# A change to a kernel

A Trainium2 kernel in raw Bass. Each change is traced through the code before it is run; then its result is given, and at the end why.

## The inputs

From the reference program:

~~~python
kernel_name = 'mk_seq_preln_d2_jaxref_r4_d866c9'
~~~

The reference program's inputs, by name, type and shape:

~~~text
L0_attn_x: float32 [16, 512, 256]
L0_attn_w_qkv: float32 [256, 768]
L0_attn_b_qkv: float32 [768]
L0_attn_w_out: float32 [256, 256]
L0_attn_b_out: float32 [256]
L0_ffn_U1: float32 [256, 64]
L0_ffn_V1: float32 [64, 1024]
L0_ffn_b1: float32 [1024]
L0_ffn_U2: float32 [1024, 64]
L0_ffn_V2: float32 [64, 256]
L0_ffn_b2: float32 [256]
L1_attn_Wqkv: float32 [16, 48]
L1_attn_bqkv: float32 [48]
L1_attn_Wr: float32 [256, 256]
L1_attn_br: float32 [256]
L1_ffn_w_up: float32 [1024, 256]
L1_ffn_w_down: float32 [256, 1024]
~~~

## The kernel

This version passes the check below. Parts that the changes do not touch are left out, as marked.

~~~python
from contextlib import ExitStack
import numpy as np
import concourse.bass as bass
from concourse import mybir
F32 = mybir.dt.float32
BF16 = mybir.dt.bfloat16
ALU = mybir.AluOpType
ACT = mybir.ActivationFunctionType
AX_X = mybir.AxisListType.X
P = 128
Q_PARTS = (0, 0, 1, 0, 2, 1)
K_PARTS = (0, 1, 0, 2, 0, 1)
# ... lines 13 to 17 left out
B_IDENT, B_DENOM, B_SCORE, B_MAX1, B_EXP1, B_PICK = 0, 128, 256, 384, 512, 640
# ... lines 19 to 36 left out
        for part in range(3):
# ... lines 38 to 42 left out
    def wait_ge(self, sem, value):
        name = sem.name
        if value > self.passed.get(name, 0):
            self.e.wait_ge(sem, value)
            self.passed[name] = value
def semaphores(nc, ctx, stage, names):
    return {n: ctx.enter_context(nc.semaphore(f"{stage}_{n}")) for n in names.split()}
class Net:
    def __init__(self, nc, ctx, B, L, D):
        self.nc, self.B, self.L, self.D = nc, B, L, D
        self.T = L // P
        sb = lambda n, s, d=F32: ctx.enter_context(nc.sbuf_tensor(n, s, d))
        self.x = sb("x", [P, B * self.T, D])
        self.cf = sb("const_f_sb", [P, F_COLS])
        self.cb = sb("const_b_sb", [P, B_COLS], BF16)
# ... lines 58 to 64 left out
        self.ident = self.cf[:, F_IDENT:F_IDENT + P]
        self.ones = self.cf[:, F_ONES:F_ONES + P]
        self.ident_b = self.cb[:, B_IDENT:B_IDENT + P]
    def xb(self, b):
        return self.x[:, b * self.T:(b + 1) * self.T, :]
    def mask(self, at):
# ... lines 71 to 86 left out
H, HD = 16, 16
HALF = 8
GROUP = 4
STACK = 6 * HD
TWO_ONES = float(np.array([0x3F803F80], np.uint32).view(np.float32)[0])
# ... lines 92 to 94 left out
    for pair in range(2):
# ... lines 96 to 101 left out
UNITS = units_of_group()
N_UNITS = len(UNITS)
PAIR_UNITS = N_UNITS // 2
HALF_UNITS = 2 * N_UNITS
WHERE = {(h, ib): (u, off) for u, segs in enumerate(UNITS) for h, ib, off in segs}
ATTEND = ((3,), (2,), (1, 0))
BACK_LAG = 10
TURN_SLOT = 3
S_BUFS, INV_BUFS, PROB_BUFS = 11, 3, 13
M_BUFS = 5
STATS_AT, XN_AT, TURN_AT, SPLIT_AT, GATHER_AT, VALUES_AT, SUFFIX_AT = 0, (1, 2), (2, 3), 4, 14, (15, 16), (17, 18)
GROUP_AT, ROW_AT = (9, 13), 14
def width(segs):
    return max(off + (ib + 1) * P for _, ib, off in segs)
def m_col(h, ib):
    return (h % 2) * 4 + ib
def attended_by(n):
# ... lines 119 to 127 stand in the diff
                     ks[0:rows, s, hh, 0:w], start=(k == 0), stop=mask is None, skip_group_check=True)
        if mask is not None:
# ... lines 130 to 136 stand in the diff
            for h in range(GROUP):
# ... lines 138 to 144 stand in the diff
    order = []
    for n in range(total + HALF_UNITS):
        half, at = divmod(n, HALF_UNITS)
        if n % PAIR_UNITS == TURN_SLOT and 0 < n // PAIR_UNITS <= total // PAIR_UNITS:
            order.append(("maxima", n // PAIR_UNITS - 1))
        for k in range(2):
            if at == GROUP_AT[k] and half:
                order.append(("group", 2 * half - 2 + k))
        if half and half % 2 == 0 and ROW_AT <= at < ROW_AT + 4:
            order.append((("turned", "projected")[(at - ROW_AT) % 2], half // 2 - 1, (at - ROW_AT) // 2))
    return {use: i + 1 for i, use in enumerate(order)}
class AttentionWeights:
    def __init__(self, net, ctx, kind, args):
        self.net, self.kind, self.args = net, kind, args
        sb = lambda n, s: ctx.enter_context(net.nc.sbuf_tensor(f"{kind}_{n}", s, F32))
        D = net.D
# ... lines 161 to 166 left out
        self.sem = ctx.enter_context(net.nc.semaphore(f"{kind}_weights_loaded"))
# ... lines 168 to 192 left out
    net.x_loaded = [ctx.enter_context(nc.semaphore(f"x{b}_loaded")) for b in range(net.B)]
# ... lines 194 to 217 left out
def ratio_prep(b, what):
    order = ["x0", "x1"] + [f"{k}{m}" for m in range(2) for k in ("q", "nq", "k", "nk", "va", "vb")]
    return len(order) * b + order.index(what) + 1
def ratio_attention(net, w):
    nc, B, L, D, T = net.nc, net.B, net.L, net.D, net.T
    halves, total = 2 * B, 2 * B * HALF_UNITS
    post = post_uses(total)
    with ExitStack() as ctx:
        s = semaphores(nc, ctx, "ratio", RATIO_SEMS)
        sb = lambda n, sh, d=F32: ctx.enter_context(nc.sbuf_tensor(f"ratio_{n}", sh, d))
        qs = sb("q_stack", [P, 2, HALF, L], BF16)
        ks = sb("k_stack", [P, 2, HALF, L], BF16)
# ... lines 230 to 233 left out
        values_ones = sb("v_ones", [P, 2, T, HALF, 32])
        prob = sb("prob", [P, PROB_BUFS, L])
        o_group = sb("o_group", [P, 2, L])
        o_tok = sb("o_tok", [P, T, D])
        oT = sb("o_T", [P, 2, L // 2])
        rec = sb("rec_den", [P, T, GROUP])
        mx = sb("max_cols", [P, M_BUFS, 8])
        neg = sb("neg_max", [P, M_BUFS, 8])
        m_rest = sb("m_rest", [P, 2, 8])
        m_parts = sb("m_parts", [P, M_BUFS, 3, 8], BF16)
        mT = sb("m_T", [24, M_BUFS, P], BF16)
# ... lines 245 to 252 left out
        den_bank, dot_banks, exp_banks, o_bank, prep_bank, post_bank = bk[0], bk[1:3], bk[3:5], bk[5], bk[6], bk[7]
        sides = "qk"
        gathered = lambda half: (s[f"gathered{half % 2}"], 16 * 14 * (half // 2 + 1))
        def pe(q):
            e = q.e
            def turn_x(b, pair):
                use = ratio_prep(b, f"x{pair}")
# ... lines 260 to 276 left out
            def values(half, pair):
                b, m = divmod(half, 2)
                q.wait_ge(s["prep_read"], ratio_prep(b, f"v{'ab'[pair]}{m}") - 1)
                for tt in range(2):
                    t = 2 * pair + tt
                    for c in range(2):
                        i = e.matmul(prep_bank[:, tt * P:(tt + 1) * P], xnT[:, c, t * P:(t + 1) * P],
                                     w.w_in[:, c, 2 * D + m * P:2 * D + (m + 1) * P], start=(c == 0), stop=(c == 1))
                i.then_inc(s["prep_filled"])
# ... lines 286 to 289 left out
            def dots(n):
# ... lines 291 to 293 left out
            def shift(n):
# ... lines 295 to 318 left out
            def turn_group(g):
                q.wait_ge(s["o_group"], g + 1)
                q.wait_ge(s["post_read"], post["group", g] - 1)
                for t in range(T):
                    i = e.transpose(post_bank[:, t * P:(t + 1) * P], o_group[:, g % 2, t * P:(t + 1) * P], net.ident)
                i.then_inc(s["post_filled"])
# ... lines 325 to 379 left out
            def exponential(n):
                wd = width(UNITS[n % N_UNITS])
                q.wait_ge(s["shifted"], n + 1)
                if n >= PROB_BUFS:
                    q.wait_ge(s["attended"], attended_by(n - PROB_BUFS))
                e.activation(prob[:, n % PROB_BUFS, 0:wd], exp_banks[n % 2][:, 0:wd], ACT.Exp).then_inc(s["prob"])
# ... lines 386 to 409 left out
            def keep_row(b, pair):
                q.wait_ge(s["post_filled"], post["turned", b, pair])
                e.activation(oT[:, :, :], post_bank[:, :].rearrange("p (c t) -> p c t", c=2), ACT.Copy).then_inc(s["post_read"])
# ... lines 413 to 435 left out
        def dve(q):
# ... lines 437 to 465 left out
            def values(half, pair):
                b, m = divmod(half, 2)
                by_head = lambda a: a.rearrange("p (h d) -> p h d", h=HALF)
                q.wait_ge(w.sem, w.loaded)
                q.wait_ge(s["v_ones"], 1)
                q.wait_ge(s["prep_filled"], ratio_prep(b, f"v{'ab'[pair]}{m}"))
                q.wait_ge(s["attended"], 3 * (2 * half - 2))
                for tt in range(2):
                    i = e.tensor_tensor(values_ones[:, half % 2, 2 * pair + tt, :, 0:HD], by_head(prep_bank[:, tt * P:(tt + 1) * P]),
                                        by_head(w.bias_v[:, m * P:(m + 1) * P]), ALU.add)
                i.then_inc(s["prep_read"])
# ... lines 477 to 496 left out
                    e.tensor_scalar(neg[:, ms, :], mx[:, ms, :], -1.0, None, ALU.mult).then_inc(s["m_neg"])
# ... lines 498 to 501 left out
                    e.tensor_copy(part(0), neg[:, ms, :]).then_inc(s["m_hi"])
                if step == 2:
                    q.wait_ge(s["m_hi"], pair + 1)
                    e.tensor_tensor(m_rest[:, 0, :], neg[:, ms, :], part(0), ALU.subtract).then_inc(s["m_rest0"])
                if step == 3:
                    q.wait_ge(s["m_rest0"], pair + 1)
                    e.tensor_copy(part(1), m_rest[:, 0, :]).then_inc(s["m_mid"])
                if step == 4:
                    q.wait_ge(s["m_mid"], pair + 1)
                    e.tensor_tensor(m_rest[:, 1, :], m_rest[:, 0, :], part(1), ALU.subtract).then_inc(s["m_rest1"])
                if step == 5:
                    q.wait_ge(s["m_rest1"], pair + 1)
                    e.tensor_copy(part(2), m_rest[:, 1, :]).then_inc(s["m_lo"])
# ... lines 515 to 517 left out
                e.tensor_copy(mT[:, pair % M_BUFS, :], post_bank[0:24, 0:P // 2].bitcast(BF16)).then_inc(s["post_read"])
# ... lines 519 to 522 left out
                e.tensor_copy(o_group[:, g % 2, :], o_bank[:, :]).then_inc(s["o_group"])
            def finish_group(g):
# ... lines 525 to 536 left out
            def add_row(b, pair):
                xs = net.x[:, b * T + 2 * pair:b * T + 2 * pair + 2, :]
                q.wait_ge(s["post_filled"], post["projected", b, pair])
                q.wait_ge(s["x_bias"], b + 1)
                e.tensor_tensor(xs, post_bank[:, :].rearrange("p (t d) -> p t d", t=2), xs, ALU.add).then_inc(s["post_read"])
# ... lines 542 to 557 left out
            for n in range(total + HALF_UNITS):
                half, at = divmod(n, HALF_UNITS)
                pair, i = divmod(n, PAIR_UNITS)
                splits = 0 < pair <= total // PAIR_UNITS and i < 2
# ... lines 562 to 583 left out
                g, part = divmod(n - BACK_LAG - N_UNITS, N_UNITS)
# ... lines 585 to 614 left out
        def sp(q):
# ... lines 616 to 629 left out
            def gather(half):
                st, sem = half % 2, gathered(half)[0]
# ... lines 632 to 657 left out
        with nc.Block() as block:
# ... lines 659 to 667 left out
            @block.gpsimd
            def _(e):
                pool(Seq(e))
# ... lines 671 to 709 stand in the diff
                     for c in "qk"]
# ... lines 711 to 717 stand in the diff
            def turn_x(b, pair):
                q.wait_ge(s["xn"], 2 * b + pair + 1)
                q.wait_ge(s["prep_read"], zeroed_prep(b, f"x{pair}") - 1)
                turn_blocks(e, prep_bank, lambda t: xn[:, t % 2, :], pair, net.ident).then_inc(s["prep_filled"])
            def project(half, side):
                b, m = divmod(half, 2)
                q.wait_ge(w.sem, w.loaded)
                q.wait_ge(s["prep_read"], zeroed_prep(b, f"{sides[side]}{m}") - 1)
                e.matmul(prep_bank[:, :], w.w_in[:, side, :], xnT[:, m, :], start=True, stop=True).then_inc(s["prep_filled"])
            def values(half, pair):
                b, m = divmod(half, 2)
                q.wait_ge(s["prep_read"], zeroed_prep(b, f"v{'ab'[pair]}{m}") - 1)
                for tt in range(2):
                    t = 2 * pair + tt
                    i = e.matmul(prep_bank[:, tt * P:(tt + 1) * P], xnT[:, m, t * P:(t + 1) * P], w.w_in[:, 2, :],
                                 start=True, stop=True)
                i.then_inc(s["prep_filled"])
            def suffix_sums(b, pair):
                q.wait_ge(s["v_flat"], 4 * b + 4)
                q.wait_ge(s["prep_read"], zeroed_prep(b, f"s{pair}") - 1)
                for tt in range(2):
                    ib = 2 * pair + tt
                    for jb in range(ib, T):
                        upper = net.cf[:, F_TRI:F_TRI + P] if jb == ib else net.ones
                        i = e.matmul(prep_bank[:, tt * 256:(tt + 1) * 256], upper, v_flat[:, jb, :],
                                     start=(jb == ib), stop=(jb == T - 1))
                i.then_inc(s["prep_filled"])
# ... lines 745 to 779 stand in the diff
                q.wait_ge(s["post_read"], post["turned", b, pair] - 1)
                turn_blocks(e, post_bank, lambda t: o_tok[:, t, :], pair, net.ident).then_inc(s["post_filled"])
            def project_row(b, pair):
                q.wait_ge(s["post_read"], post["projected", b, pair] - 1)
                for tt in range(2):
                    for c in range(2):
                        i = e.matmul(post_bank[:, tt * D:(tt + 1) * D], oT[:, c, tt * P:(tt + 1) * P],
                                     w.w_o[:, c, :], start=(c == 0), stop=(c == 1))
                i.then_inc(s["post_filled"])
            def prepare(half, at):
                b, m = divmod(half, 2)
                if m == 0 and at in TURN_AT:
# ... lines 792 to 824 stand in the diff
                cols = slice(b * T, (b + 1) * T)
                q.wait_ge(s["bn_aggr"], b + 1)
                e.activation(net.rstd[:, cols], net.mean_var[:, cols, 1], ACT.Ln, bias=net.eps_ln[:, :]).then_inc(s["log_var"])
                q.wait_ge(s["log_var"], b + 1)
                e.activation(net.rstd[:, cols], net.rstd[:, cols], ACT.Exp, scale=-0.5).then_inc(s["rstd"])
            def keep_x(b, pair):
                q.wait_ge(s["prep_filled"], zeroed_prep(b, f"x{pair}"))
                e.activation(xnT[:, :, pair * 256:(pair + 1) * 256],
                             prep_bank[:, :].rearrange("p (c t) -> p c t", c=2), ACT.Copy).then_inc(s["prep_read"])
            def split(half, side):
                b, m = divmod(half, 2)
                q.wait_ge(w.sem, w.loaded)
                q.wait_ge(s["prep_filled"], zeroed_prep(b, f"{sides[side]}{m}"))
                q.wait_ge(s[f"parts_{sides[side]}"], 16 * half)
                e.activation(parts[:, side, 0, :], prep_bank[:, :], ACT.Identity, bias=w.bias_qk[:, side:side + 1]).then_inc(s["hi"])
            def keep_suffix(b, pair):
                q.wait_ge(s["prep_filled"], zeroed_prep(b, f"s{pair}"))
                q.wait_ge(s["masked_part"], 4 * (b - 1))
# ... lines 843 to 863 stand in the diff
            def prepare(half, at):
                b, m = divmod(half, 2)
                if m == 0 and at == STATS_AT:
                    root(b)
                if m == 0 and at in TURN_AT:
# ... lines 869 to 890 stand in the diff
            e = q.e
            def normal(b, pair):
                q.wait_ge(s["rstd"], b + 1)
                q.wait_ge(s["bn_aggr"], b + 1)
                q.wait_ge(s["prep_filled"], zeroed_prep(b, "x0") if pair else zeroed_prep(b - 1, "x1") if b else 0)
                for tt in range(2):
                    t = b * T + 2 * pair + tt
                    i = e.tensor_scalar(xn[:, tt, :], net.x[:, t, :], net.mean_var[:, t, 0:1],
                                        net.rstd[:, t:t + 1], ALU.subtract, ALU.mult)
# ... lines 900 to 909 left out
            def values(half, pair):
                b, m = divmod(half, 2)
                q.wait_ge(w.sem, w.loaded)
                q.wait_ge(s["v_ones"], 1)
                q.wait_ge(s["prep_filled"], zeroed_prep(b, f"v{'ab'[pair]}{m}"))
                q.wait_ge(s["attended"], 3 * (2 * half - 2))
                q.wait_ge(s["v_flat"], 2 * (half - 2) + pair + 1)
                for tt in range(2):
                    i = e.tensor_tensor(values_ones[:, half % 2, 2 * pair + tt, :, 0:HD], by_head(prep_bank[:, tt * P:(tt + 1) * P]),
                                        by_head(w.bias_v[:, m * P:(m + 1) * P]), ALU.add)
                i.then_inc(s["prep_read"])
# ... lines 921 to 959 stand in the diff
                out = o_tok[:, :, gb * 64:(gb + 1) * 64].rearrange("p t (h d) -> p t h d", h=GROUP)
                sums, cnt = num[:, g % 2, :, :, :], c_cnt[:, g % 2, :, :]
                q.wait_ge(s["post_filled"], post["group", g])
                q.wait_ge(s["masked_part"], g + 1)
                q.wait_ge(s["o_tok"], g)
                e.tensor_tensor(rec[:, :, :], view[:, :, :, HD], cnt, ALU.add).then_inc(s["den_sum"])
                e.tensor_tensor(sums, view[:, :, :, 0:HD], sums, ALU.add).then_inc(s["post_read"])
                q.wait_ge(s["den_sum"], g + 1)
                e.reciprocal(rec[:, :, :], rec[:, :, :]).then_inc(s["rec_den"])
                q.wait_ge(s["rec_den"], g + 1)
                q.wait_ge(s["post_read"], post["group", g])
                if b:
                    q.wait_ge(s["post_filled"], post["turned", b - 1, 1])
                e.tensor_tensor(out, sums, rec[:, :, :].unsqueeze(3).to_broadcast([P, T, GROUP, HD]), ALU.mult).then_inc(s["o_tok"])
            def add_row(b, pair):
                xs = net.x[:, b * T + 2 * pair:b * T + 2 * pair + 2, :]
                q.wait_ge(s["post_filled"], post["projected", b, pair])
                q.wait_ge(s["x_bias"], b + 1)
                e.tensor_tensor(xs, post_bank[:, :].rearrange("p (t d) -> p t d", t=2), xs, ALU.add).then_inc(s["post_read"])
            def prepare(half, at):
                b, m = divmod(half, 2)
                if m == 0 and at == STATS_AT:
                    net.row_stats(q, b, net.stats_in, s["bn_stats"], s["bn_aggr"])
                if m == 0 and at in XN_AT:
# ... lines 984 to 1014 stand in the diff
            e = q.e
            def split(half, side):
                q.wait_ge(s["mid"], 2 * half + side + 1)
                e.tensor_tensor(parts[:, side, 2, :], rest[:, :], parts[:, side, 1, :], ALU.subtract).then_inc(s["lo"])
            def flat_values(half, pair):
                b, m = divmod(half, 2)
                q.wait_ge(s["prep_read"], zeroed_prep(b, f"v{'ab'[pair]}{m}"))
                q.wait_ge(s["prep_filled"], zeroed_prep(b - 1, "s1") if b else 0)
                for tt in range(2):
                    t = 2 * pair + tt
                    i = e.tensor_copy(by_head(v_flat[:, t, m * P:(m + 1) * P]), values_ones[:, half % 2, t, :, 0:HD])
                i.then_inc(s["v_flat"])
            def masked_part(g):
                b, gb = divmod(g, 4)
                q.wait_ge(s["c_masked"], 2 * g + 2)
# ... lines 1030 to 1061 stand in the diff
            e = q.e
            def send_parts(half, side):
                q.wait_ge(s["lo"], 2 * half + side + 1)
                q.wait_ge(s["hi"], 2 * half + side + 1)
                if half >= 2:
                    q.wait_ge(*gathered(half - 2))
# ... lines 1068 to 1094 stand in the diff
                sp(Seq(e))
            @block.scalar
            def _(e):
# ... lines 1098 to 1116 left out
        self.net, self.args = net, args
        sb = lambda n, s: ctx.enter_context(net.nc.sbuf_tensor(f"ternary_{n}", s, F32))
        self.up = sb("w_up_T", [P, 2, F])
        self.down = sb("w_down_T", [P, FC, net.D])
def lowrank_feed_forward(net, args, ternary, zeroed):
    nc, B, L, D, T = net.nc, net.B, net.L, net.D, net.T
    n_slots = B * FC
    PREP_AT = {"xa": 1, "xb": 2, "rank": 3}
    W_FIRST, TURNS = 17, 16
# ... lines 1126 to 1130 left out
    order = [(0, "xa"), (0, "xb"), (0, "rank")]
    for n in range(n_slots):
        b, f = divmod(n, FC)
        for what, at in PREP_AT.items():
# ... lines 1135 to 1141 left out
    prep = {use: i + 1 for i, use in enumerate(order)}
    post = lambda b, pair: 2 * b + pair + 1
    with ExitStack() as ctx:
        sb = lambda n, s, d=F32: ctx.enter_context(nc.sbuf_tensor(n, s, d))
# ... lines 1146 to 1148 left out
        scale = sb("lowrank_x_scale", [P, B * T])
# ... lines 1150 to 1166 left out
        h_banks, prep_bank, post_bank, down_banks = bk[0:2], bk[2], bk[3], bk[4:8]
# ... lines 1168 to 1305 left out
                e.tensor_tensor(xs, post_bank[:, :].rearrange("p (t d) -> p t d", t=2), xs, ALU.add).then_inc(s["post_read"])
# ... lines 1307 to 1326 left out
                e.tensor_tensor(net.xb(b), net.xb(b), b2[:, :].unsqueeze(1).to_broadcast([P, T, D]), ALU.add).then_inc(s["x_bias"])
# ... lines 1328 to 1383 left out
    nc, B, L, D, T = net.nc, net.B, net.L, net.D, net.T
    n_slots = B * FC
    with ExitStack() as ctx:
        sb = lambda n, s, d=F32: ctx.enter_context(nc.sbuf_tensor(f"ternary_{n}", s, d))
        s = semaphores(nc, ctx, "ternary", """std scale rms xn turned xnT up gelu h_squared h_summed down h_rows h_rms
            h_rms_eps h_scale x_added stored""")
        scale = sb("x_scale", [P, B * T])
# ... lines 1391 to 1395 left out
        total = sb("square_sum", [P, 2, L])
        hs = sb("h_scale", [P, 2, T])
        bk = net.banks
        h_banks, prep_bank, post_bank, down_banks = bk[0:2], bk[2], bk[3], bk[4:8]
# ... lines 1400 to 1507 left out
            e.tensor_tensor(scale[:, :], scale[:, :], rms[:, :], ALU.mult).then_inc(s["scale"])
# ... lines 1509 to 1555 left out
def two_layer_kernel(nc, a, out):
    B, L, D = a["L0_attn_x"].shape
    with ExitStack() as ctx:
        net = Net(nc, ctx, B, L, D)
# ... lines 1560 to 1589 left out
~~~

## The check

Each version is built for the chip and then run in the instruction-level simulator with its race detector on. The run must end, and the outputs must be finite and agree with the reference within bounds. A version can fail by a data race, a semaphore race, a deadlock, NaN or inf, wrong values, a read of memory that it has not written, or a refusal by the build. The simulator fills memory that was never written with NaN and refuses most reads of bytes that still belong to an earlier tile.

## Change 1, to the kernel above

~~~diff
--- before.py
+++ after.py
@@ -119,9 +119,9 @@
     g, u = divmod(n, N_UNITS)
     part = max(k for k, blocks in enumerate(ATTEND) for _, ib, _ in UNITS[u] if ib in blocks)
     return 3 * g + part + 1
-def product(e, net, n, bank, qs, ks, rows, mask):
+def product(e, net, n, bank, qs, ks, rows, mask, stacks=2):
     g, u = divmod(n, N_UNITS)
-    s = (g // 2) % 2
+    s = (g // 2) % stacks
     for k, (h, ib, off) in enumerate(UNITS[u]):
         w, hh = (ib + 1) * P, (g % 2) * GROUP + h
         i = e.matmul(bank[:, off:off + w], qs[0:rows, s, hh, ib * P:(ib + 1) * P],
@@ -130,7 +130,7 @@
             i = e.matmul(bank[:, off + w - P:off + w], net.ident_b, net.mask(mask),
                          start=False, stop=True, skip_group_check=True)
     return i
-def attend(e, g, part, o_bank, values_ones, prob):
+def attend(e, g, part, o_bank, values_ones, prob, bufs=PROB_BUFS):
     vs, base = (g // 2) % 2, g * N_UNITS
     for ib in ATTEND[part]:
         for jb in range(ib + 1):
@@ -138,7 +138,7 @@
                 u, off = WHERE[h, ib]
                 i = e.matmul(o_bank[32 * h:32 * h + 32, ib * P:(ib + 1) * P],
                              values_ones[:, vs, jb, (g % 2) * GROUP + h, :],
-                             prob[:, (base + u) % PROB_BUFS, off + jb * P:off + (jb + 1) * P],
+                             prob[:, (base + u) % bufs, off + jb * P:off + (jb + 1) * P],
                              start=(jb == 0), stop=(jb == ib), skip_group_check=True)
     return i
 def post_uses(total):
@@ -671,39 +671,82 @@
             @block.tensor
             def _(e):
                 pe(Seq(e))
+ZEROED_LAG = 16
+FOLD_PROBS = 11
+STACKS, FOLDS, TURNED = 3, 8, 3
+FOLD_ROWS = 3
+F_GATHER_AT = 10
+GROUPS_FROM, ROWS_FROM = ZEROED_LAG + N_UNITS + 5, ZEROED_LAG + 4 * N_UNITS + 7
+def group_at(n, groups):
+    g, at = divmod(n - GROUPS_FROM, N_UNITS)
+    return g if at == 0 and 0 <= g < groups else None
+def row_at(n, rows):
+    b, at = divmod(n - ROWS_FROM, 2 * HALF_UNITS)
+    return (b, at) if at < 4 and 0 <= b < rows else (None, None)
+def fold_uses(total):
+    order = []
+    for n in range(total + 3 * HALF_UNITS):
+        if n % PAIR_UNITS == TURN_SLOT and 0 < n // PAIR_UNITS <= total // PAIR_UNITS:
+            order.append(("maxima", n // PAIR_UNITS - 1))
+        if group_at(n, total // N_UNITS) is not None:
+            order.append(("group", group_at(n, total // N_UNITS)))
+        b, at = row_at(n, total // HALF_UNITS // 2)
+        if b is not None:
+            order.append((("turned", "projected")[at % 2], b, at // 2))
+    return {use: i + 1 for i, use in enumerate(order)}
 ZEROED_SEMS = """bn_stats bn_aggr out_stats out_aggr log_var rstd xn prep_filled prep_read hi mid lo
-    parts_q parts_k gathered0 gathered1 v_ones v_flat dots maxima m_neg c_masked m_hi m_rest0 m_mid m_rest1 m_lo
-    post_filled post_read shifted prob attended o_group masked_part den_sum rec_den o_tok x_bias"""
-def zeroed_prep(b, what):
-    order = ["x0", "x1"] + [f"{k}{m}" for m in range(2) for k in ("q", "k", "va", "vb")] + ["s0", "s1"]
-    return len(order) * b + order.index(what) + 1
+    parts_q parts_k gathered0 gathered1 gathered2 v_ones v_flat k_ones dots maxima m_zero m_neg c_masked m_hi m_rest m_mid m_lo
+    m_folded0 m_folded1 m_folded2 m_folded3 post_filled post_read shifted prob attended o_group masked_part den_sum rec_den o_tok x_bias"""
+OWN_VALUES_AT, OWN_SUFFIX_AT = (0, 1), (7, 8)
+def zeroed_prep_uses(B):
+    order = []
+    def ahead(half, at):
+        b, m = divmod(half, 2)
+        if m == 0 and at in TURN_AT:
+            order.append((b, f"x{TURN_AT.index(at)}"))
+        if SPLIT_AT <= at < SPLIT_AT + 2:
+            order.append((b, f"{'qk'[at - SPLIT_AT]}{m}"))
+    for at in range(HALF_UNITS):
+        ahead(0, at)
+    for n in range(2 * B * HALF_UNITS):
+        half, at = divmod(n, HALF_UNITS)
+        b, m = divmod(half, 2)
+        if half + 1 < 2 * B:
+            ahead(half + 1, at)
+        if at in OWN_VALUES_AT:
+            order.append((b, f"v{'ab'[OWN_VALUES_AT.index(at)]}{m}"))
+        if m and at in OWN_SUFFIX_AT:
+            order.append((b, f"s{OWN_SUFFIX_AT.index(at)}"))
+    return {use: i + 1 for i, use in enumerate(order)}
 def zeroed_attention(net, w):
     nc, B, L, D, T = net.nc, net.B, net.L, net.D, net.T
     halves, total = 2 * B, 2 * B * HALF_UNITS
-    post = post_uses(total)
+    post = fold_uses(total)
+    prep = zeroed_prep_uses(B)
+    zeroed_prep = lambda b, what: prep[b, what]
     with ExitStack() as ctx:
         s = semaphores(nc, ctx, "zeroed", ZEROED_SEMS)
         sb = lambda n, sh, d=F32: ctx.enter_context(nc.sbuf_tensor(f"zeroed_{n}", sh, d))
-        qs = sb("q_stack", [P, 2, HALF, L], BF16)
-        ks = sb("k_stack", [P, 2, HALF, L], BF16)
+        qs = sb("q_stack", [P, STACKS, HALF, L], BF16)
+        ks = sb("k_stack", [P, STACKS, HALF, L], BF16)
         xnT = sb("xn_T", [P, 2, L])
         xn = sb("xn", [P, 2, D])
         parts = sb("parts", [P, 2, 3, L], BF16)
         rest = sb("rest", [P, L])
         values_ones = sb("v_ones", [P, 2, T, HALF, 32])
-        prob = sb("prob", [P, PROB_BUFS, L])
-        o_group = sb("o_group", [P, 2, L])
+        prob = sb("prob", [P, FOLD_PROBS, L])
+        o_group = sb("o_group", [P, L])
         o_tok = sb("o_tok", [P, T, D])
         oT = sb("o_T", [P, 2, L // 2])
         rec = sb("rec_den", [P, T, GROUP])
-        mx = sb("max_cols", [P, M_BUFS, 8])
-        neg = sb("neg_max", [P, M_BUFS, 8])
-        m_rest = sb("m_rest", [P, 2, 8])
-        m_parts = sb("m_parts", [P, M_BUFS, 3, 8], BF16)
-        mT = sb("m_T", [24, M_BUFS, P], BF16)
+        mx = sb("max_cols", [P, FOLDS, 8])
+        neg = sb("neg_max", [P, FOLDS, 8])
+        m_rest = sb("m_rest", [P, 8])
+        m_parts = sb("m_parts", [P, TURNED, P], BF16)
+        mT = sb("m_T", [8 * FOLD_ROWS, TURNED, P], BF16)
         v_flat = sb("v_flat", [P, T, D])
         suffix = sb("v_suffix", [P, 2, T, D])
-        c_masked = sb("c_masked", [P, M_BUFS, 8])
+        c_masked = sb("c_masked", [P, FOLDS, 8])
         num = sb("numer", [P, 2, T, GROUP, HD])
         c_cnt = sb("c_count", [P, 2, T, GROUP])
         part_dram = [[nc.dram_tensor(f"zeroed_parts_{c}{i}", [3, P, L], BF16, kind="Internal").ap() for i in range(2)]
@@ -711,7 +754,8 @@
         bk = net.banks
         dot_banks, exp_banks, o_bank, prep_bank, post_bank = bk[0:3], bk[3:5], bk[5], bk[6], bk[7]
         sides = "qk"
-        gathered = lambda half: (s[f"gathered{half % 2}"], 16 * 12 * (half // 2 + 1))
+        gathered = lambda half: (s[f"gathered{half % STACKS}"], 16 * 12 * (half // STACKS + 1))
+        folded = lambda pair: (s[f"m_folded{pair % 4}"], 16 * FOLD_ROWS * (pair // 4 + 1))
         by_head = lambda a: a.rearrange("p (h d) -> p h d", h=HALF)
         def pe(q):
             e = q.e
@@ -745,35 +789,31 @@
             def dots(n):
                 q.wait_ge(*gathered(n // HALF_UNITS))
                 q.wait_ge(s["maxima"], n - 2)
-                product(e, net, n, dot_banks[n % 3], qs, ks, STACK, B_MAX1).then_inc(s["dots"])
+                product(e, net, n, dot_banks[n % 3], qs, ks, STACK, B_MAX1, STACKS).then_inc(s["dots"])
             def shift(n):
                 g, u = divmod(n, N_UNITS)
-                pair, bank, st = n // PAIR_UNITS, exp_banks[n % 2], (g // 2) % 2
-                q.wait_ge(s["post_read"], post["maxima", pair])
+                pair, bank, st = n // PAIR_UNITS, exp_banks[n % 2], (g // 2) % STACKS
+                q.wait_ge(*folded(pair))
                 q.wait_ge(s["prob"], n - 1)
                 first = True
                 for h, ib, off in UNITS[u]:
-                    wd, hh, c = (ib + 1) * P, (g % 2) * GROUP + h, m_col(h, ib)
+                    wd, hh = (ib + 1) * P, (g % 2) * GROUP + h
                     for jb in range(ib + 1):
-                        e.matmul(bank[:, off + jb * P:off + (jb + 1) * P], ks[0:STACK, st, hh, jb * P:(jb + 1) * P],
-                                 qs[0:STACK, st, hh, ib * P:(ib + 1) * P], start=first, stop=False, skip_group_check=True)
+                        e.matmul(bank[:, off + jb * P:off + (jb + 1) * P], ks[0:STACK + FOLD_ROWS, st, hh, jb * P:(jb + 1) * P],
+                                 qs[0:STACK + FOLD_ROWS, st, hh, ib * P:(ib + 1) * P], start=first, stop=False, skip_group_check=True)
                         first = False
-                    e.matmul(bank[:, off:off + wd], net.cb[0:24, B_PICK + c * P:B_PICK + (c + 1) * P],
-                             mT[:, pair % M_BUFS, :].unsqueeze(1).to_broadcast([24, ib + 1, P]),
-                             start=False, stop=False, skip_group_check=True)
                     i = e.matmul(bank[:, off + wd - P:off + wd], net.ident_b, net.mask(B_EXP1),
                                  start=False, stop=True, skip_group_check=True)
                 i.then_inc(s["shifted"])
             def turn_maxima(pair):
                 q.wait_ge(s["m_lo"], pair + 1)
                 q.wait_ge(s["post_read"], post["maxima", pair] - 1)
-                e.transpose(post_bank[0:24, 0:P // 2].bitcast(BF16),
-                            m_parts[:, pair % M_BUFS, :, :].rearrange("p r c -> p (r c)"), net.ident_b).then_inc(s["post_filled"])
+                e.transpose(post_bank[:, 0:P // 2].bitcast(BF16), m_parts[:, pair % TURNED, :], net.ident_b).then_inc(s["post_filled"])
             def turn_group(g):
                 q.wait_ge(s["o_group"], g + 1)
                 q.wait_ge(s["post_read"], post["group", g] - 1)
                 for t in range(T):
-                    i = e.transpose(post_bank[:, t * P:(t + 1) * P], o_group[:, g % 2, t * P:(t + 1) * P], net.ident)
+                    i = e.transpose(post_bank[:, t * P:(t + 1) * P], o_group[:, t * P:(t + 1) * P], net.ident)
                 i.then_inc(s["post_filled"])
             def turn_row(b, pair):
                 q.wait_ge(s["o_tok"], 4 * b + 4)
@@ -792,33 +832,37 @@
                     turn_x(b, TURN_AT.index(at))
                 if SPLIT_AT <= at < SPLIT_AT + 2:
                     project(half, at - SPLIT_AT)
-                if at in VALUES_AT:
-                    values(half, VALUES_AT.index(at))
-                if m == 1 and at in SUFFIX_AT:
-                    suffix_sums(b, SUFFIX_AT.index(at))
+            def prepare_own(half, at):
+                if at in OWN_VALUES_AT:
+                    values(half, OWN_VALUES_AT.index(at))
+                if half % 2 and at in OWN_SUFFIX_AT:
+                    suffix_sums(half // 2, OWN_SUFFIX_AT.index(at))
             for at in range(HALF_UNITS):
                 prepare(0, at)
-            for n in range(total + HALF_UNITS):
+            for n in range(total + 3 * HALF_UNITS):
                 half, at = divmod(n, HALF_UNITS)
                 if n < total:
                     dots(n)
                 if half + 1 < halves:
                     prepare(half + 1, at)
+                if half < halves:
+                    prepare_own(half, at)
                 if n % PAIR_UNITS == TURN_SLOT and 0 < n // PAIR_UNITS <= total // PAIR_UNITS:
                     turn_maxima(n // PAIR_UNITS - 1)
-                if half and at in GROUP_AT:
-                    turn_group(2 * half - 2 + GROUP_AT.index(at))
-                if half and half % 2 == 0 and ROW_AT <= at < ROW_AT + 4:
-                    pair, projected = divmod(at - ROW_AT, 2)
-                    (project_row if projected else turn_row)(half // 2 - 1, pair)
-                if 0 <= n - BACK_LAG < total:
-                    shift(n - BACK_LAG)
-                g, part = divmod(n - BACK_LAG - N_UNITS, N_UNITS)
+                g = group_at(n, total // N_UNITS)
+                if g is not None:
+                    turn_group(g)
+                b, step = row_at(n, B)
+                if b is not None:
+                    (project_row if step % 2 else turn_row)(b, step // 2)
+                if 0 <= n - ZEROED_LAG < total:
+                    shift(n - ZEROED_LAG)
+                g, part = divmod(n - ZEROED_LAG - N_UNITS, N_UNITS)
                 if 0 <= g < total // N_UNITS and part < len(ATTEND):
                     q.wait_ge(s["prob"], (g + 1) * N_UNITS)
                     q.wait_ge(s["prep_read"], zeroed_prep(g // 4, f"vb{g // 2 % 2}"))
                     q.wait_ge(s["o_group"], g)
-                    attend(e, g, part, o_bank, values_ones, prob).then_inc(s["attended"])
+                    attend(e, g, part, o_bank, values_ones, prob, FOLD_PROBS).then_inc(s["attended"])
         def act(q):
             e = q.e
             def root(b):
@@ -843,21 +887,21 @@
                 e.activation(suffix[:, b % 2, 2 * pair:2 * pair + 2, :], prep_bank[:, :].rearrange("p (t d) -> p t d", t=2),
                              ACT.Copy).then_inc(s["prep_read"])
             def masked_weight(pair):
-                ms = pair % M_BUFS
+                ms = pair % FOLDS
                 q.wait_ge(s["m_neg"], pair + 1)
-                q.wait_ge(s["masked_part"], (pair - M_BUFS) // 2 + 1)
+                q.wait_ge(s["masked_part"], (pair - FOLDS) // 2 + 1)
                 e.activation(c_masked[:, ms, :], neg[:, ms, :], ACT.Exp, scale=0.25).then_inc(s["c_masked"])
             def exponential(n):
                 wd = width(UNITS[n % N_UNITS])
                 q.wait_ge(s["shifted"], n + 1)
-                if n >= PROB_BUFS:
-                    q.wait_ge(s["attended"], attended_by(n - PROB_BUFS))
-                e.activation(prob[:, n % PROB_BUFS, 0:wd], exp_banks[n % 2][:, 0:wd], ACT.Exp, scale=0.25).then_inc(s["prob"])
+                if n >= FOLD_PROBS:
+                    q.wait_ge(s["attended"], attended_by(n - FOLD_PROBS))
+                e.activation(prob[:, n % FOLD_PROBS, 0:wd], exp_banks[n % 2][:, 0:wd], ACT.Exp, scale=0.25).then_inc(s["prob"])
             def keep_group(g):
                 q.wait_ge(s["attended"], 3 * g + 3)
-                if g >= 2:
-                    q.wait_ge(s["post_filled"], post["group", g - 2])
-                e.activation(o_group[:, g % 2, :], o_bank[:, :], ACT.Copy).then_inc(s["o_group"])
+                if g:
+                    q.wait_ge(s["post_filled"], post["group", g - 1])
+                e.activation(o_group[:, :], o_bank[:, :], ACT.Copy).then_inc(s["o_group"])
             def keep_row(b, pair):
                 q.wait_ge(s["post_filled"], post["turned", b, pair])
                 e.activation(oT[:, :, :], post_bank[:, :].rearrange("p (c t) -> p c t", c=2), ACT.Copy).then_inc(s["post_read"])
@@ -869,22 +913,26 @@
                     keep_x(b, TURN_AT.index(at))
                 if SPLIT_AT <= at < SPLIT_AT + 2:
                     split(half, at - SPLIT_AT)
-                if m == 1 and at in SUFFIX_AT:
-                    keep_suffix(b, SUFFIX_AT.index(at))
+            def prepare_own(half, at):
+                if half % 2 and at in OWN_SUFFIX_AT:
+                    keep_suffix(half // 2, OWN_SUFFIX_AT.index(at))
             e.preload_act_table_set("natural_log_exp_and_others")
             for at in range(HALF_UNITS):
                 prepare(0, at)
-            for n in range(total + HALF_UNITS):
+            for n in range(total + 3 * HALF_UNITS):
                 half, at = divmod(n, HALF_UNITS)
-                if n % PAIR_UNITS == 0 and 0 < n <= total:
+                if n % PAIR_UNITS == 2 and 0 < n // PAIR_UNITS <= total // PAIR_UNITS:
                     masked_weight(n // PAIR_UNITS - 1)
                 if half + 1 < halves:
                     prepare(half + 1, at)
-                if half and half % 2 == 0 and at in (ROW_AT, ROW_AT + 2):
-                    keep_row(half // 2 - 1, (at - ROW_AT) // 2)
-                if 0 <= n - BACK_LAG < total:
-                    exponential(n - BACK_LAG)
-                g, part = divmod(n - BACK_LAG - N_UNITS, N_UNITS)
+                if half < halves:
+                    prepare_own(half, at)
+                b, step = row_at(n, B)
+                if b is not None and step % 2 == 0:
+                    keep_row(b, step // 2)
+                if 0 <= n - ZEROED_LAG < total:
+                    exponential(n - ZEROED_LAG)
+                g, part = divmod(n - ZEROED_LAG - N_UNITS, N_UNITS)
                 if 0 <= g < total // N_UNITS and part == len(ATTEND) - 1:
                     keep_group(g)
         def dve(q):
@@ -921,39 +969,15 @@
             def maxima(n):
                 pair, bank = n // PAIR_UNITS, dot_banks[n % 3]
                 q.wait_ge(s["dots"], n + 1)
-                q.wait_ge(s["m_neg"], pair - M_BUFS + 1)
+                q.wait_ge(s["m_neg"], pair - FOLDS + 1)
                 for h, ib, off in UNITS[n % N_UNITS]:
                     c = m_col(h, ib)
-                    i = e.tensor_reduce(mx[:, pair % M_BUFS, c:c + 1], bank[:, off:off + (ib + 1) * P], AX_X, ALU.max)
+                    i = e.tensor_reduce(mx[:, pair % FOLDS, c:c + 1], bank[:, off:off + (ib + 1) * P], AX_X, ALU.max)
                 i.then_inc(s["maxima"])
-            def split_maxima(pair, step):
-                ms = pair % M_BUFS
-                part = lambda k: m_parts[:, ms, k, :]
-                if step == 0:
-                    q.wait_ge(s["maxima"], (pair + 1) * PAIR_UNITS)
-                    q.wait_ge(s["c_masked"], pair - M_BUFS + 1)
-                    e.tensor_scalar(neg[:, ms, :], mx[:, ms, :], 0.0, -1.0, ALU.max, ALU.mult).then_inc(s["m_neg"])
-                if step == 1:
-                    q.wait_ge(s["m_neg"], pair + 1)
-                    if pair >= M_BUFS:
-                        q.wait_ge(s["post_filled"], post["maxima", pair - M_BUFS])
-                    e.tensor_copy(part(0), neg[:, ms, :]).then_inc(s["m_hi"])
-                if step == 2:
-                    q.wait_ge(s["m_hi"], pair + 1)
-                    e.tensor_tensor(m_rest[:, 0, :], neg[:, ms, :], part(0), ALU.subtract).then_inc(s["m_rest0"])
-                if step == 3:
-                    q.wait_ge(s["m_rest0"], pair + 1)
-                    e.tensor_copy(part(1), m_rest[:, 0, :]).then_inc(s["m_mid"])
-                if step == 4:
-                    q.wait_ge(s["m_mid"], pair + 1)
-                    e.tensor_tensor(m_rest[:, 1, :], m_rest[:, 0, :], part(1), ALU.subtract).then_inc(s["m_rest1"])
-                if step == 5:
-                    q.wait_ge(s["m_rest1"], pair + 1)
-                    e.tensor_copy(part(2), m_rest[:, 1, :]).then_inc(s["m_lo"])
             def keep_maxima(pair):
                 q.wait_ge(s["post_filled"], post["maxima", pair])
-                q.wait_ge(s["shifted"], (pair + 1 - M_BUFS) * PAIR_UNITS)
-                e.tensor_copy(mT[:, pair % M_BUFS, :], post_bank[0:24, 0:P // 2].bitcast(BF16)).then_inc(s["post_read"])
+                q.wait_ge(*folded(pair - TURNED))
+                e.tensor_copy(mT[:, pair % TURNED, :], post_bank[0:8 * FOLD_ROWS, 0:P // 2].bitcast(BF16)).then_inc(s["post_read"])
             def finish_group(g):
                 b, gb = divmod(g, 4)
                 view = post_bank[:, :].rearrange("p (t h c) -> p t h c", t=T, h=GROUP)
@@ -984,31 +1008,30 @@
                     normal(b, XN_AT.index(at))
                 if SPLIT_AT <= at < SPLIT_AT + 2:
                     split(half, at - SPLIT_AT)
-                if at in VALUES_AT:
-                    values(half, VALUES_AT.index(at))
+            def prepare_own(half, at):
+                if at in OWN_VALUES_AT:
+                    values(half, OWN_VALUES_AT.index(at))
+            e.memset(ks[STACK:P, :, :, :].rearrange("p s h t -> p (s h t)").bitcast(F32), TWO_ONES).then_inc(s["k_ones"])
             for at in range(HALF_UNITS):
                 prepare(0, at)
-            for n in range(total + HALF_UNITS):
+            for n in range(total + 3 * HALF_UNITS):
                 half, at = divmod(n, HALF_UNITS)
                 pair, i = divmod(n, PAIR_UNITS)
-                splits = 0 < pair <= total // PAIR_UNITS and i < 2
-                if splits:
-                    split_maxima(pair - 1, 3 * i)
                 if n < total:
                     maxima(n)
-                if splits:
-                    split_maxima(pair - 1, 3 * i + 1)
-                    split_maxima(pair - 1, 3 * i + 2)
                 if half + 1 < halves:
                     prepare(half + 1, at)
+                if half < halves:
+                    prepare_own(half, at)
                 if i == TURN_SLOT and 0 < pair <= total // PAIR_UNITS:
                     keep_maxima(pair - 1)
-                if half and at in GROUP_AT:
-                    finish_group(2 * half - 2 + GROUP_AT.index(at))
-                if half and half % 2 == 0 and at in (ROW_AT + 1, ROW_AT + 3):
-                    b = half // 2 - 1
-                    add_row(b, (at - ROW_AT) // 2)
-                    if at == ROW_AT + 3:
+                g = group_at(n, total // N_UNITS)
+                if g is not None:
+                    finish_group(g)
+                b, step = row_at(n, B)
+                if b is not None and step % 2:
+                    add_row(b, step // 2)
+                    if step == 3:
                         q.wait_ge(s["post_read"], post["projected", b, 1])
                         net.row_stats(q, b, net.stats_out, s["out_stats"], s["out_aggr"])
         def pool(q):
@@ -1030,32 +1053,58 @@
                 q.wait_ge(s["prep_read"], zeroed_prep(b, "s1"))
                 q.wait_ge(s["o_tok"], g - 1)
                 for k in range(2):
-                    c = c_masked[:, (2 * g + k) % M_BUFS, :].rearrange("p (h t) -> p t h", h=2)
+                    c = c_masked[:, (2 * g + k) % FOLDS, :].rearrange("p (h t) -> p t h", h=2)
                     sums = suffix[:, b % 2, :, gb * 64 + k * 32:gb * 64 + (k + 1) * 32]
                     e.tensor_tensor(num[:, g % 2, :, 2 * k:2 * k + 2, :], sums.rearrange("p t (h d) -> p t h d", h=2),
                                     c.unsqueeze(3).to_broadcast([P, T, 2, HD]), ALU.mult)
                     i = e.tensor_tensor(c_cnt[:, g % 2, :, 2 * k:2 * k + 2], c,
                                         net.cf[:, F_COUNT:F_COUNT + T].unsqueeze(2).to_broadcast([P, T, 2]), ALU.mult)
                 i.then_inc(s["masked_part"])
+            def split_maxima(pair):
+                ms = pair % FOLDS
+                part = lambda k: m_parts[:, pair % TURNED, 8 * k:8 * k + 8]
+                q.wait_ge(s["maxima"], (pair + 1) * PAIR_UNITS)
+                q.wait_ge(s["c_masked"], pair - FOLDS + 1)
+                e.tensor_scalar(neg[:, ms, :], mx[:, ms, :], 0.0, -1.0, ALU.max, ALU.mult).then_inc(s["m_neg"])
+                q.wait_ge(s["m_neg"], pair + 1)
+                if pair >= TURNED:
+                    q.wait_ge(s["post_filled"], post["maxima", pair - TURNED])
+                else:
+                    q.wait_ge(s["m_zero"], 1)
+                e.tensor_copy(part(0), neg[:, ms, :]).then_inc(s["m_hi"])
+                q.wait_ge(s["m_hi"], pair + 1)
+                e.tensor_tensor(m_rest[:, :], neg[:, ms, :], part(0), ALU.subtract).then_inc(s["m_rest"])
+                q.wait_ge(s["m_rest"], pair + 1)
+                e.tensor_copy(part(1), m_rest[:, :]).then_inc(s["m_mid"])
+                q.wait_ge(s["m_mid"], pair + 1)
+                e.tensor_tensor(part(2), m_rest[:, :], part(1), ALU.subtract).then_inc(s["m_lo"])
             def prepare(half, at):
                 if SPLIT_AT <= at < SPLIT_AT + 2:
                     split(half, at - SPLIT_AT)
-                if at in VALUES_AT:
-                    flat_values(half, VALUES_AT.index(at))
+            def prepare_own(half, at):
+                if at in OWN_VALUES_AT:
+                    flat_values(half, OWN_VALUES_AT.index(at))
             e.memset(values_ones[:, :, :, :, HD:32], 1.0).then_inc(s["v_ones"])
+            q.wait_ge(s["v_ones"], 1)
+            e.memset(m_parts[:, :, :], 0.0).then_inc(s["m_zero"])
             for at in range(HALF_UNITS):
                 prepare(0, at)
-            for n in range(total + HALF_UNITS):
+            for n in range(total + 3 * HALF_UNITS):
                 half, at = divmod(n, HALF_UNITS)
+                pair, i = divmod(n, PAIR_UNITS)
+                if i == 1 and 0 < pair <= total // PAIR_UNITS:
+                    split_maxima(pair - 1)
                 if half + 1 < halves:
                     prepare(half + 1, at)
-                if half and half % 2 == 0 and at == ROW_AT:
-                    b = half // 2 - 1
+                if half < halves:
+                    prepare_own(half, at)
+                b, step = row_at(n, B)
+                if step == 0:
                     q.wait_ge(w.sem, w.loaded)
                     q.wait_ge(s["xn"], 2 * b + 2)
                     e.tensor_tensor(net.xb(b), net.xb(b), w.bias_o[:, :].unsqueeze(1).to_broadcast([P, T, D]),
                                     ALU.add).then_inc(s["x_bias"])
-                g, part = divmod(n - BACK_LAG - N_UNITS, N_UNITS)
+                g, part = divmod(n - ZEROED_LAG - N_UNITS, N_UNITS)
                 if 0 <= g < total // N_UNITS and part == len(ATTEND) - 1:
                     masked_part(g)
         def sp(q):
@@ -1068,27 +1117,41 @@
                 e.dma_start(part_dram[side][half % 2].rearrange("r p t -> p r t"),
                             parts[:, side, :, :]).then_inc(s[f"parts_{sides[side]}"], 16)
             def gather(half):
-                st, sem = half % 2, gathered(half)[0]
+                st, dst, sem = half % 2, half % STACKS, gathered(half)[0]
                 for c in sides:
                     q.wait_ge(s[f"parts_{c}"], 16 * (half + 1))
-                q.wait_ge(s["dots"], (half - 1) * HALF_UNITS)
-                q.wait_ge(s["shifted"], (half - 1) * HALF_UNITS)
+                q.wait_ge(s["dots"], (half + 1 - STACKS) * HALF_UNITS)
+                q.wait_ge(s["shifted"], (half + 1 - STACKS) * HALF_UNITS)
                 for stack, side, order in ((qs, 0, Q_PARTS), (ks, 1, K_PARTS)):
                     for strip, part in enumerate(order):
-                        e.dma_start(stack[strip * HD:(strip + 1) * HD, st, :, :],
+                        e.dma_start(stack[strip * HD:(strip + 1) * HD, dst, :, :],
                                     part_dram[side][st][part].rearrange("(h d) t -> d h t", d=HD)).then_inc(sem, 16)
+            def fold(pair):
+                half, at = divmod(pair, 4)
+                if pair == 0:
+                    q.wait_ge(s["k_ones"], 1)
+                q.wait_ge(s["post_read"], post["maxima", pair])
+                q.wait_ge(s["shifted"], (pair + 1 - 4 * STACKS) * PAIR_UNITS)
+                if pair >= 4:
+                    q.wait_ge(s["shifted"], (pair - 4) * PAIR_UNITS + 1)
+                for k in range(FOLD_ROWS):
+                    e.dma_start(qs[STACK + k:STACK + k + 1, half % STACKS, 2 * at:2 * at + 2, :],
+                                mT[8 * k:8 * k + 8, pair % TURNED, :]).then_inc(folded(pair)[0], 16)
             def prepare(half, at):
                 if SPLIT_AT <= at < SPLIT_AT + 2:
                     send_parts(half, at - SPLIT_AT)
             for at in range(HALF_UNITS):
                 prepare(0, at)
             gather(0)
-            for n in range(total):
+            for n in range(total + HALF_UNITS):
                 half, at = divmod(n, HALF_UNITS)
+                pair, i = divmod(n, PAIR_UNITS)
                 if half + 1 < halves:
                     prepare(half + 1, at)
-                    if at == GATHER_AT:
+                    if at == F_GATHER_AT:
                         gather(half + 1)
+                if i == TURN_SLOT and 0 < pair <= total // PAIR_UNITS:
+                    fold(pair - 1)
         with nc.Block() as block:
             @block.sync
             def _(e):
~~~

### Trace

**Step 1. Hunks in order.**
- `product`: stack index `% stacks`, default 2. `attend`: prob index `% bufs`, default `PROB_BUFS`.
- New constants, `group_at`, `row_at`, `fold_uses`, new semaphores, and `zeroed_prep_uses` for the prep bank order.
- Buffers: qs/ks get 3 slots, prob 11, o_group 1, mx/neg/c_masked 8, m_parts [P,3,128], mT [24,3,128], m_rest one.
- PE: `shift` contracts 99 rows and drops the pick matmul. `turn_maxima` transposes 128x128. Values and suffix move to `prepare_own`.
- ACT: masked_weight slot, prob count, single o_group. DVE: ones memset, maxima split removed. Pool: gets `split_maxima` and an m_parts memset. SP: 3-slot gather and `fold` DMAs.

**Step 2. Sizes.** `fold` treats 4 pairs as one half. A pair of heads has 2*(128+256+384+512)=2560 columns, or 5 banks of 512. That gives PAIR_UNITS 5, N_UNITS 10, HALF_UNITS 20, total 40B, and 8B pairs. Ratio calls keep the defaults 2 and 13, so they are unchanged.

**Step 3. Does the fold place the right numbers?** mT row 8k+c holds part k of column c=(h%2)*4+ib. The destination is qs row 96+k, heads 2at and 2at+1, all L, so flat order is (h%2)*512+ib*128+p = c*128+p. The source [8,128] and the destination [1,2,512] both hold 1024 elements in that order. ks rows 96..98 are 1.0, so each score gains hi+mid+lo of −max for its query, which is what the pick matmul added. The shapes differ in rank; the Trainium skill does not say whether the builder minds. This stays a small risk.

**Step 4. Who writes rows 96..98 before `shift` reads them?** For ks, the DVE memset covers partitions 96..127: 3*8*512 bf16 = 6144 fp32 words, each holding two 0x3F80 patterns, incrementing k_ones. `fold(0)` waits k_ones and PE waits folded(0), so the chain holds. The gathers write only rows 0..95 and `dots` reads only `0:STACK`. For qs, `fold(pair)` waits `post_read` for maxima pair, and PE waits `folded(pair)`. No unwritten row is read, because the slice stops at 99.

**Step 5. Can a folded semaphore be met by the wrong DMAs?** Pair p uses m_folded{p%4}, target 48*(p//4+1), from three DMAs of 16. Pair 4 shares with pair 0 and waits shifted >= 1; shift(0) itself waited for 48. Pair 7 waits shifted >= 16, and shift(15) belongs to pair 3. Two rounds are therefore never in flight together. keep_maxima(3) waits folded(0)=48; for pair 0, folded(-3) is 48*(−1+1)=0, so no wait. qs slot reuse: pair 12 waits shifted >= 5 by the slot rule and >= 41 by the other, after pair 0's shifts.

**Step 6. Gather with three stacks.** gather(3) waits dots >= 20 and shifted >= 20, so half 0's readers of slot 0 are finished. gathered0 goes 192 to 384, and dots(0) waited 192 before. send_parts(2) waits gathered(0), which protects DRAM slot 0. SP issues gather(half+1) at slot 20half+10; its shifted target 20(half−1) is reached by PE slot 20half−5. It cannot stall.

**Step 7. Maxima path on Pool.** `split_maxima(p)` waits maxima 5p+5, then c_masked p−7 (reader of neg slot p−8 finished). DVE writes mx after m_neg >= p−7. The part writes wait m_zero for p<3 or the transpose of p−3. m_rest has one copy: pair p writes it after m_neg >= p+1 and m_hi >= p+1, increments from Pool instructions behind the previous reader. The same partitions belong to the same Q7 core, so cross-core staleness does not arise. Each read after write has its own wait. All operands are in SBUF, legal for Pool.

**Step 8. Transpose.** m_parts[:, slot, :] is [128,128] bf16 with zeros beyond 24. Output `post_bank[:, 0:64].bitcast(BF16)` is 128x128 of the same dtype, with aligned even runs. The DVE copy reads 24 rows. PE waited m_lo. It is well formed.

**Step 9. Do the prep counts match PE order?** PE runs prepare(0,·), then per slot prepare(half+1) and prepare_own(half). `zeroed_prep_uses` repeats exactly that: x at 2,3; q,k at 4,5; v at 0,1; s at 7,8. xnT for b+1 is written at at=2,3 of half 2b+1, after values for that half at 0,1, and keep_x waits the later count. values(half) waits attended 3(2half−2); group 2half−3 ends at PE slot 20half−2, before slot 20half. flat_values(b) waits s1 of b−1. These close.

**Step 10. Post bank order.** Groups fall at slots 31+10g, rows at 40b+63..66, maxima at slots ending 3 or 8. At slot 63, maxima precedes row in `fold_uses` and on PE. finish_group(4b+3) is slot 40b+61, before turn_row at 63. finish_group(4b) at 40b+31 waits turned(b−1,1), slot 40b+25. The last row is slot 40B+26, under 40B+60.

**Step 11. Deadlock around 11 prob slots and one o_group?** exponential(12), ACT slot 28, needs attend(0,2), PE slot 28. Before it PE runs suffix_sums(0,1), which needs keep_suffix(0,0), issued on ACT slot 27 before that exponential. turn_maxima(4) needs Pool slot 26. shift(12) needs prob >= 11, met by exponential(10). So attend(0,2) issues. keep_group(g), slot 10g+28, waits turn_group(g−1), PE slot 10g+21, and attend(g) waits o_group g, slot 10g+18. masked_part(4b) waits s1, ACT slot 40b+28, while finish_group is at 40b+31. There is no cycle.

**Step 12. c_masked and suffix.** masked_weight(8) waits masked_part >= 1, the reader of pair 0. keep_suffix waits masked_part 4(b−1), right for two slots. Pool's `if step == 0` is false for None.

**Step 13. Space.** Stacks add 16384 B; prob and o_group free 6144; the small buffers add about 272. Net growth is 10512 B. The printed zeroed buffers sum to about 119 KB, against about 208 KiB usable; the global total cannot be formed from the printed lines.

**Step 14. Weighing.** No fault has been found. The riskiest new access is `shift` reading qs rows 96..98, closed by `q.wait_ge(*folded(pair))` together with the fold's wait on `shifted`. Remaining doubt lies in the reshaping DMA and in left-out lines. The forecast is a pass.

Verdict before the run: it passes the check (chance of passing: 83 in 100).

### Result

The version passed the check. It also gave the right result on a Trainium2 chip.

## Why change 1 passed

A near version failed with a semaphore race:

~~~text
SemaphoreRace: SP (I-31013) increments semaphore 221:zeroed_m_folded from 48 to 64 and is not ordered after PE (I-40762)'s wait for it >= 48, which can be met by SP (I-30995) (incremented it to 16), SP (I-30996) (incremented it to 32), SP (I-30997) (incremented it to 48) and also by SP (I-30996) (incremented it to 32), SP (I-30997) (incremented it to 48) and this update: on hardware the wait may pass after either.
~~~

From that version to this one (the hunks that bear on the fault; 8 others are left out):

~~~diff
--- before.py
+++ after.py
@@ -697,12 +697,32 @@
 ZEROED_SEMS = """bn_stats bn_aggr out_stats out_aggr log_var rstd xn prep_filled prep_read hi mid lo
     parts_q parts_k gathered0 gathered1 gathered2 v_ones v_flat k_ones dots maxima m_zero m_neg c_masked m_hi m_rest m_mid m_lo
-    m_kept m_folded post_filled post_read shifted prob attended o_group masked_part den_sum rec_den o_tok x_bias"""
-def zeroed_prep(b, what):
-    order = ["x0", "x1"] + [f"{k}{m}" for m in range(2) for k in ("q", "k", "va", "vb")] + ["s0", "s1"]
-    return len(order) * b + order.index(what) + 1
+    m_folded0 m_folded1 m_folded2 m_folded3 post_filled post_read shifted prob attended o_group masked_part den_sum rec_den o_tok x_bias"""
+OWN_VALUES_AT, OWN_SUFFIX_AT = (0, 1), (7, 8)
+def zeroed_prep_uses(B):
+    order = []
+    def ahead(half, at):
+        b, m = divmod(half, 2)
+        if m == 0 and at in TURN_AT:
+            order.append((b, f"x{TURN_AT.index(at)}"))
+        if SPLIT_AT <= at < SPLIT_AT + 2:
+            order.append((b, f"{'qk'[at - SPLIT_AT]}{m}"))
+    for at in range(HALF_UNITS):
+        ahead(0, at)
+    for n in range(2 * B * HALF_UNITS):
+        half, at = divmod(n, HALF_UNITS)
+        b, m = divmod(half, 2)
+        if half + 1 < 2 * B:
+            ahead(half + 1, at)
+        if at in OWN_VALUES_AT:
+            order.append((b, f"v{'ab'[OWN_VALUES_AT.index(at)]}{m}"))
+        if m and at in OWN_SUFFIX_AT:
+            order.append((b, f"s{OWN_SUFFIX_AT.index(at)}"))
+    return {use: i + 1 for i, use in enumerate(order)}
 def zeroed_attention(net, w):
     nc, B, L, D, T = net.nc, net.B, net.L, net.D, net.T
     halves, total = 2 * B, 2 * B * HALF_UNITS
     post = fold_uses(total)
+    prep = zeroed_prep_uses(B)
+    zeroed_prep = lambda b, what: prep[b, what]
     with ExitStack() as ctx:
         s = semaphores(nc, ctx, "zeroed", ZEROED_SEMS)
@@ -736,5 +756,5 @@
         sides = "qk"
         gathered = lambda half: (s[f"gathered{half % STACKS}"], 16 * 12 * (half // STACKS + 1))
-        folded = lambda pair: 16 * FOLD_ROWS * (pair + 1)
+        folded = lambda pair: (s[f"m_folded{pair % 4}"], 16 * FOLD_ROWS * (pair // 4 + 1))
         by_head = lambda a: a.rearrange("p (h d) -> p h d", h=HALF)
         def pe(q):
@@ -774,5 +794,5 @@
                 g, u = divmod(n, N_UNITS)
                 pair, bank, st = n // PAIR_UNITS, exp_banks[n % 2], (g // 2) % STACKS
-                q.wait_ge(s["m_folded"], folded(pair))
+                q.wait_ge(*folded(pair))
                 q.wait_ge(s["prob"], n - 1)
                 first = True
@@ -951,5 +977,5 @@
             def keep_maxima(pair):
                 q.wait_ge(s["post_filled"], post["maxima", pair])
-                q.wait_ge(s["m_folded"], folded(pair - TURNED))
+                q.wait_ge(*folded(pair - TURNED))
                 e.tensor_copy(mT[:, pair % TURNED, :], post_bank[0:8 * FOLD_ROWS, 0:P // 2].bitcast(BF16)).then_inc(s["post_read"])
             def finish_group(g):
@@ -1101,7 +1133,9 @@
                 q.wait_ge(s["post_read"], post["maxima", pair])
                 q.wait_ge(s["shifted"], (pair + 1 - 4 * STACKS) * PAIR_UNITS)
+                if pair >= 4:
+                    q.wait_ge(s["shifted"], (pair - 4) * PAIR_UNITS + 1)
                 for k in range(FOLD_ROWS):
                     e.dma_start(qs[STACK + k:STACK + k + 1, half % STACKS, 2 * at:2 * at + 2, :],
-                                mT[8 * k:8 * k + 8, pair % TURNED, :]).then_inc(s["m_folded"], 16)
+                                mT[8 * k:8 * k + 8, pair % TURNED, :]).then_inc(folded(pair)[0], 16)
             def prepare(half, at):
                 if SPLIT_AT <= at < SPLIT_AT + 2:
~~~

The easiest place to break is the completion count of the small `fold` DMAs. Each pair sends `FOLD_ROWS` = 3 DMAs of 16 each. The near version counted every pair on one `m_folded`, with target 48 for pair 0. The message shows that PE's wait for 48 could be met by pair 0's three increments, or by two of them plus the update 48 to 64. Pair 0's three DMAs bring the count to 48, so the update from 48 to 64 is pair 1's first DMA. Nothing held it behind PE's wait or behind pair 0's three increments, so the wait did not prove that all three of pair 0's rows had landed: the second way to meet it leaves out I-30995, pair 0's first DMA.

The rule comes from the message and from the Trainium skill's DMA page: DMAs in flight together must not share a semaphore whose partial counts are waited on.

Here pair p uses `m_folded{pair % 4}`, so pair 1 cannot fill pair 0's count. Pair 4 returns to semaphore 0 only after `q.wait_ge(s["shifted"], (pair - 4) * PAIR_UNITS + 1)`, which is `shifted >= 1`. `shift(0)` waited for 48 before it could increment `shifted`. The DVE wait `folded(pair - TURNED)` is safe too: `fold(4)` waits for the `post_read` of maxima 4, which follows `keep_maxima(3)` and its wait for 48. The moved values and suffix work has no part in the message.

The trace in hindsight. The forecast was right. Step 5 decided it: pair 4 waits `shifted >= 1`, pair 7 waits `shifted >= 16`, and each follows a PE wait on the same semaphore's earlier round. Step 2's ten units per group rest on the left-out packing; the printed widths, 5120 columns in banks of 512, support it. Step 13 also leaned on unprinted lines, for the global space. The pass settles step 3's doubt about the [8,128] to [1,2,512] DMA, and the space left open in step 13; the chip run gave the right result as well.

To carry over. When a change adds several small DMAs per round, check that no later round can increment the same semaphore before every waiter of the earlier round has passed, unless it is ordered after all the increments of the earlier round. With rotating semaphores, find the wait that holds back the round that reuses one.
